# A change to a kernel

A Trainium2 kernel in raw Bass. Each change is traced through the code before it is run; then its result is given, and at the end why.

## The inputs

The reference program's inputs, by name, type and shape:

~~~text
L0_attn_x: float32 [4, 512, 512]
L0_attn_Wq: float32 [512, 2048]
L0_attn_Wk: float32 [512, 2048]
L0_attn_Wv: float32 [512, 2048]
L0_attn_Wa: float32 [512, 2048]
L0_attn_ba: float32 [2048]
L0_attn_Wb: float32 [512, 16]
L0_attn_bb: float32 [16]
L0_attn_Wg: float32 [512, 2048]
L0_attn_Wo: float32 [2048, 512]
L0_attn_cqw: float32 [2048, 1, 4]
L0_attn_cqb: float32 [2048]
L0_attn_ckw: float32 [2048, 1, 4]
L0_attn_ckb: float32 [2048]
L0_attn_cvw: float32 [2048, 1, 4]
L0_attn_cvb: float32 [2048]
L0_attn_ln_w: float32 [128]
L0_attn_ln_b: float32 [128]
L0_ffn_W_up: float32 [2048, 512]
L0_ffn_W_gate: float32 [2048, 512]
L0_ffn_W_down: float32 [512, 2048]
~~~

## The kernel

This version passes the check below. Parts that the changes do not touch are left out, as marked.

~~~python
import numpy as np
import concourse.bass as bass
from concourse import mybir
from contextlib import ExitStack
F32 = mybir.dt.float32
F32R = mybir.dt.float32r
ALU = mybir.AluOpType
ACT = mybir.ActivationFunctionType
AX = mybir.AxisListType
P = 128
B, S, HID = 4, 512, 512
NH, DV, KW = 16, 128, 4
E = 2048
HB = NH * B
CH = 32
NCH = S // CH
BL = 8
NBL = CH // BL
PAIRS = BL * (BL - 1) // 2
KT = HID // P
TOK = B * S
CT = B * CH
# ... lines 23 to 30 left out
    def sb(self, name, shape, dt=F32):
        return self.ctx.enter_context(self.nc.sbuf_tensor(f"{self.phase}_{name}", shape, dt))
    def ps(self, name):
        return self.ctx.enter_context(self.nc.psum_tensor(f"{self.phase}_{name}", [P, 512], F32))
    def sem(self, name):
        return self.ctx.enter_context(self.nc.semaphore(f"{self.phase}_{name}"))
# ... lines 37 to 41 left out
def projections(nc, x, w_mats, ba, wb, bb, conv_w, conv_b, scr):
    with ExitStack() as ctx:
# ... lines 44 to 55 left out
        outs = {n: m.sb(f"o_{n}", [P, NCH, B, CH]) for n in ("q", "k", "ng", "vt", "A", "g")}
        r_out = m.sb("r_out", [P, 2, NCH, B, NBL])
# ... lines 58 to 65 left out
        s_x = [m.sem(f"x{i}") for i in range(4)]
# ... lines 67 to 74 left out
        s_w = [m.sem(f"w{i}") for i in range(5)]
# ... lines 76 to 86 left out
        s_ng = m.sem("ng")
# ... lines 88 to 90 left out
        s_st = {n: m.sem(f"st_{n}") for n in ("q", "k", "ng", "vt", "A", "g", "r")}
# ... lines 92 to 94 left out
        st_dram = {n: scr[n].rearrange("n c h t -> c h n t") for n in outs}
        A, G = 3, 4
# ... lines 97 to 103 left out
        def _(sp):
            for i in range(NT):
                if i >= 4:
                    sp.wait_ge(s_xt, i - 3)
                sp.dma_start(x_in[:, i % 4, :, :], x_rows[i, :, :].rearrange("p (k d) -> p k d", k=KT)).then_inc(s_x[i % 4], 16)
# ... lines 109 to 118 left out
            for mat in range(5):
                sp.dma_start(w_in[:, mat, :, :], w_dram[mat][:, 0, :, :]).then_inc(s_w[mat], 16)
            sp.wait_ge(s_beta, B)
            for b in range(B):
                sp.dma_start(scr["beta"].rearrange("h (c b t) -> h b c t", b=B, t=CH)[:, b, :, :],
                             beta[:, b, :].rearrange("h (c t) -> h c t", t=CH)).then_inc(s_bst, 16)
            sp.wait_ge(s_bst, 16 * B)
            def weights(h):
                sp.wait_ge(s_wlo, 5 * h + 1)
                for mat in range(5):
                    sp.dma_start(w_in[:, mat, :, :], w_dram[mat][:, h, :, :]).then_inc(s_w[mat], 16)
            def head(h, first, left):
                if not first:
                    sp.wait_ge(s_st["ng"], 16 * h)
                sp.dma_start(outs["ng"][:, :, :, :].rearrange("p c b t -> p (c b t)"),
                             scr["beta"][h, :].partition_broadcast(P)).then_inc(s_bb, 16)
# ... lines 135 to 143 left out
                store("ng")
# ... lines 145 to 150 left out
                for i in range(2):
                    sp.dma_start(scr["r"].rearrange("i n c h b k -> i c h n (b k)")[i, :, h, :, :],
# ... lines 153 to 165 left out
        def _(pool):
# ... lines 167 to 171 left out
            at = lambda t, i: t[:, :, :].rearrange("p b (c n i) -> p i b c n", n=NBL, i=BL)[:, i]
# ... lines 173 to 177 left out
            def head(h, first):
                n = [0]
                def step(ins):
# ... lines 181 to 183 left out
                def mul(out, in0, in1, after=None):
                    if after:
                        pool.wait_ge(s_pr, N_PR * h + after)
                    return step(nc.gpsimd.tensor_tensor(out, in0, in1, ALU.mult))
# ... lines 188 to 193 left out
                step(nc.gpsimd.memset(to(tI, mid), 1.0))
                step(nc.gpsimd.tensor_copy(to(tI, mid - 1), at(av, mid - 1)))
# ... lines 196 to 198 left out
                step(nc.gpsimd.tensor_copy(to(tI, 5), at(ra, 4)))
# ... lines 200 to 202 left out
                step(nc.gpsimd.tensor_copy(to(tA, 2), at(ra, 3)))
                k = mul(to(tA, 0), to(tA, 1), at(ra, 1), k)
                step(nc.gpsimd.tensor_copy(to(tA, 4), at(av, 4)))
# ... lines 206 to 211 left out
                k = mul(rv[:, 0, :, 1:, 0:1], to(tA, 7)[:, :, :-1, NBL - 1:], to(tI, 0)[:, :, 1:, 0:1])
                for j in range(1, NBL):
                    before = rv[:, 1, :, :, j - 1:j] if j > 1 else rv[:, 0, :, :, 0:1]
                    k = mul(rv[:, 1, :, :, j:j + 1], before, rv[:, 0, :, :, j:j + 1], k)
                step(nc.gpsimd.tensor_copy(rv[:, 1, :, :, 0:1], rv[:, 0, :, :, 0:1]))
# ... lines 217 to 221 left out
        def _(act):
# ... lines 223 to 233 left out
            for mat in range(5):
                act.wait_ge(s_w[mat], 16)
# ... lines 236 to 238 left out
            def head(h, first, more):
                def split(mat):
                    if more:
                        act.wait_ge(s_w[mat], 16 * h + 32)
# ... lines 243 to 281 left out
        def _(pe):
            pe.wait_ge(s_id, 2)
            for i in range(NT):
                pe.wait_ge(s_x[i % 4], 16 * (i // 4 + 1))
# ... lines 286 to 322 left out
        def _(dve):
# ... lines 324 to 339 left out
            def scaled_v(h):
                dve.wait_ge(s_silu, 3 * h)
                dve.wait_ge(s_pr, N_PR * h)
                for b in range(B):
                    out = outs["vt"][:, :, b, :]
                    last = nc.vector.scalar_tensor_tensor(out=out, in0=tile(cv[2], b), scalar=float(DV) ** 0.5, in1=out,
                                                          op0=ALU.mult, op1=ALU.mult)
                last.then_inc(s_vt, 1)
            def head(h, first, more):
# ... lines 349 to 352 left out
                for mat in range(3):
# ... lines 354 to 363 left out
                    nc.vector.tensor_scalar(out, yy[:, :, KW - 1:], tap(KW - 1), bias, ALU.mult, ALU.add).then_inc(s_tap, 1)
                    for k in range(KW - 1):
                        dve.wait_ge(s_tap, 12 * h + KW * mat + k + 1)
                        nc.vector.scalar_tensor_tensor(out=out, in0=yy[:, :, k:k + S], scalar=tap(k), in1=out,
                                                       op0=ALU.mult, op1=ALU.add).then_inc(s_tap, 1)
# ... lines 369 to 371 left out
                for b in range(B):
                    dve.wait_ge(s_mm, TILES * h + PER_MAT * A + b + 1)
                    nc.vector.tensor_scalar(av[:, b, :], bank[PER_MAT * A + b][:, :], ba_sb[:, bass.ds(h, 1)], Z_MIN,
                                            ALU.add, ALU.max).then_inc(s_z, 1)
                split(A)
                dve.wait_ge(s_exp, h + 1)
                nc.vector.tensor_scalar(ra[:, :, :], ra[:, :, :], 1.0, None, ALU.add).then_inc(s_ra, 1)
                dve.wait_ge(s_ra, h + 1)
                dve.wait_ge(s_bb, 16 * h + 16)
                for b in range(B):
                    out = outs["ng"][:, :, b, :]
                    last = nc.vector.scalar_tensor_tensor(out=out, in0=tile(ra, b), scalar=-1.0 / DV, in1=out,
                                                          op0=ALU.mult, op1=ALU.mult)
                last.then_inc(s_ng, 1)
                split(G)
            head(0, True, True)
            with dve.Fori(1, NH - 1) as h:
                head(h, False, True)
            head(NH - 1, False, False)
            scaled_v(NH)
def recurrence(nc, scr):
    GR = HB // 4
    off = [sum(BL - 1 - i for i in range(j)) for j in range(BL)]
    HALF, QUART = HB // 2, HB // 4
    with ExitStack() as ctx:
        m = Mem(nc, ctx, "pb")
        kq = [m.sb(f"kq{i}", [P, 2, HB, CH]) for i in range(2)]
        ng = m.sb("ng", [P, HB, CH])
        rr = [m.sb(f"rr{i}", [P, 2, HB, NBL]) for i in range(2)]
        vt = m.sb("vt", [P, HB, CH])
        W = m.sb("W", [P, HB, CH])
        O = [m.sb(f"O{i}", [P, HB, CH]) for i in range(2)]
        X = m.sb("X", [P, HB, CH])
        XT = m.sb("XT", [P, GR, P])
        KTr = m.sb("KT", [P, GR, P])
        Gm = m.sb("Gm", [P, GR, 2, 4, CH])
        mask = m.sb("mask", [P, 2, 4, CH])
# ... lines 409 to 415 stand in the diff
        ps = [m.ps(f"ps{i}") for i in range(8)]
        psT, psD, wx = ps[0:2], ps[2:6], ps[6:8]
        w_of = [t[:, 0:HALF * BL].rearrange("p (h t) -> p h t", t=BL) for t in wx]
        x_of = [t[:, HALF * BL:2 * HALF * BL].rearrange("p (h t) -> p h t", t=BL) for t in wx]
        s_id = m.sem("id")
        s_mask = m.sem("mask")
        s_kq = [m.sem(f"kq{i}") for i in range(2)]
        s_ngl = m.sem("ngl")
        s_rl = [m.sem(f"rl{i}") for i in range(2)]
        s_vl = m.sem("vl")
        s_crl = m.sem("crl")
        s_cr = m.sem("cr")
        s_cw = m.sem("cw")
# ... lines 429 to 435 stand in the diff
        s_de = m.sem("de")
        s_gm = m.sem("gm")
        s_w = m.sem("w")
        s_x = m.sem("x")
        s_mul = m.sem("mul")
        s_add = m.sem("add")
        s_wv = m.sem("wv")
        s_tk = m.sem("tk")
        s_wn = m.sem("wn")
        s_rs = m.sem("rs")
        s_us = m.sem("us")
        s_os = [m.sem(f"os{i}") for i in range(2)]
        T_START, T_CH = 12, 32
        T_GRAM = [4, 9, 12, 13]
        T_KT = [22, 23, 26, 27]
        T_XT, T_XT_LAST = [0, 5, 10, 14, 18, 24, 28, 30], [0, 4, 8, 10, 12, 14, 16, 18]
# ... lines 452 to 462 stand in the diff
        flat = lambda t: t.rearrange("p h t -> p (h t)")
        window = lambda w: (slice(16 * w, 16 * w + 16), slice(max(16 * w - BL, 0), 16 * w + BL))
        solved = lambda c, n: 4 * BL * (NBL * c + n + 2)
        @block.sync
        def _(sp):
            def load(dst, name, c, sem):
                sp.dma_start(flat(dst), flat(scr[name][c, :, :, :])).then_inc(sem, 16)
            def load_kq(c, p):
                load(kq[p][:, 0, :, :], "k", c, s_kq[p])
                load(kq[p][:, 1, :, :], "q", c, s_kq[p])
                for i in range(2):
                    sp.dma_start(flat(rr[p][:, i, :, :]), scr["r"][i, c, :, :, :, :].rearrange("p h b n -> p (h b n)")).then_inc(s_rl[p], 16)
            def load_crow(c, hf):
                sp.dma_start(flat(crow[:, :, :]), scr["crow"][c, HALF * hf:HALF * (hf + 1), :].rearrange("h v -> (h v)").partition_broadcast(P)).then_inc(s_crl, 16)
            def write_gram(c, at, j):
                sp.wait_ge(s_te, at + 1 + 4)
                sp.dma_start(scr["gram"][c, 0:CH * HB * CH].rearrange("(j x) -> j x", j=CH)[:, 512 * j:512 * j + 512],
                             gst[:, j % 2, :]).then_inc(s_gw[j % 2], 16)
            def compact(c):
                for k in range(2):
                    sp.wait_ge(s_gw[k], 32 * (c + 1))
                row = HB * CH
                with nc.allow_non_contiguous_dma(reason="compaction to the pairs, once per chunk"):
                    for j in range(BL - 1):
                        first = j * row + j + 1
                        src = scr["gram"][c, first:first + NBL * (BL * row + BL)].rearrange("(n s) -> n s", n=NBL)[:, 0:row]
# ... lines 489 to 527 stand in the diff
                write_gram(0, j, j)
            load(vt[:, :, :], "vt", 0, s_vl)
# ... lines 530 to 536 stand in the diff
            load_kq(1, 1)
            sp.wait_ge(s_cw, 16)
            load_crow(0, 0)
            with sp.Fori(0, NCH // 2 - 1) as i:
                for p in range(2):
                    chunk(i * 2 + p, p, True, True)
            chunk(NCH - 2, 0, True, False)
            chunk(NCH - 1, 1, False, False)
            for p in range(2):
                sp.wait_ge(s_os[p], 8 * NCH + 16 * p)
        def over_chunks(eng, chunk):
            with eng.Fori(0, NCH // 2 - 1) as i:
                for p in range(2):
                    chunk(i * 2 + p, i, p, True)
            chunk(NCH - 2, NCH // 2 - 1, 0, True)
            chunk(NCH - 1, NCH // 2 - 1, 1, False)
        @block.gpsimd
        def _(pool):
            tt = nc.gpsimd.tensor_tensor
            make_identity(nc, pool, ident, s_id)
            nc.gpsimd.memset(warm[:, :], 1.0).then_inc(s_id, 1)
            nc.gpsimd.memset(UT[:, :, :], 0.0).then_inc(s_te, 4)
            nc.gpsimd.memset(O[1][:, :, :], 0.0).then_inc(s_os[1], 16)
            nc.gpsimd.memset(X[:, :, :], 0.0).then_inc(s_x, 4 * BL)
            nc.gpsimd.memset(tmp[:, :, :], 0.0).then_inc(s_de, 4)
            nc.gpsimd.memset(mask[:, :, :, :], 1.0).then_inc(s_mask, 1)
            pool.wait_ge(s_mask, 1)
            nc.gpsimd.affine_select(out=mask[:, :, :, :], in_=mask[:, :, :, :], compare_op=ALU.is_ge, fill=0.0, base=0,
                                    pattern=[[0, 2], [-CH, 4], [0, CH]], channel_multiplier=1).then_inc(s_mask, 1)
            pool.wait_ge(s_mask, 2)
            nc.gpsimd.affine_select(out=mask[:, 0, :, :], in_=mask[:, 0, :, :], compare_op=ALU.is_ge, fill=0.0, base=0,
                                    pattern=[[CH, 4], [1, CH]], channel_multiplier=-1).then_inc(s_mask, 1)
            rows = mask[:, 1, :, :].rearrange("p i (n t) -> p i n t", t=BL)
            nc.gpsimd.affine_select(out=rows, in_=rows, compare_op=ALU.is_ge, fill=0.0, base=BL - 1,
                                    pattern=[[CH, 4], [BL, NBL], [0, BL]], channel_multiplier=-1).then_inc(s_mask, 1)
            def masked(made, w, hf):
                pool.wait_ge(s_te, made + 4)
                for a, steps in enumerate(window(w)):
                    gm = Gm[:, 8 * hf:8 * hf + 8, a, :, steps]
                    by = mask[:, a, :, steps].unsqueeze(1).broadcast_to([P, 8, 4, steps.stop - steps.start])
                    tt(gm, gm, by, ALU.mult).then_inc(s_gm, 1)
            def decay(e):
                uu = UT[:, 8 * e:8 * e + 8, :]
                tt(uu, uu, crow[:, 8 * (e % 4):8 * (e % 4) + 8, :], ALU.mult).then_inc(s_us, 1)
            def less_v(c, at, hf):
                pool.wait_ge(s_vl, 16 * c + 16)
                pool.wait_ge(s_de, at + 4)
# ... lines 584 to 594 stand in the diff
                    for hf in range(2):
                        if n + 1 < NBL:
                            pool.wait_ge(s_tp, T_START + T_CH * c + t_xt(n, hf, more) + 2)
                            xx = X[:, HALF * hf:HALF * (hf + 1), 0:BL * (n + 1)]
                            by = rr[p][:, 0, HALF * hf:HALF * (hf + 1), n + 1:n + 2].broadcast_to([P, HALF, BL * (n + 1)])
                            tt(xx, xx, by, ALU.mult).then_inc(s_rs, 1)
                        if (n, hf) == (0, 0):
                            less_v(c, D_START + D_CH * c, 1)
                        if n == 0:
                            masked(T_START + T_CH * c + t_later(hf, more) + 2, 1, hf)
                        if 2 * n + hf in (3, 4) and more:
                            masked(T_START + T_CH * c + t_first(2 * n + hf - 3) + 2, 0, 2 * n + hf - 3)
                        if n + 1 < NBL and more:
                            if (n, hf) == (1, 0):
                                pool.wait_ge(s_crl, 32 * c + 32)
                                pool.wait_ge(s_dp, D_START + D_CH * c)
                            decay(2 + 2 * n + hf)
            pool.wait_ge(s_mask, 4)
            for hf in range(2):
                masked(8 + 2 * hf + 2, 0, hf)
            over_chunks(pool, chunk)
        @block.scalar
        def _(act):
            def copy_t(at, j, out):
                act.wait_ge(s_tp, at + j + 1)
                nc.scalar.activation(out, psT[j % 2][:, :].rearrange("p (g k) -> p g k", g=4), ACT.Copy).then_inc(s_te, 1)
            def copy_x(c, n, hf):
                act.wait_ge(s_x, 4 * BL * (NBL * c + n + 1) + 2 * BL * (hf + 1))
                nc.scalar.activation(X[:, HALF * hf:HALF * (hf + 1), BL * n:BL * (n + 1)], x_of[hf], ACT.Copy).then_inc(s_xc, 1)
            def copy_gram(at, t, j, c, fresh=False):
                if j >= 2 or not fresh:
                    act.wait_ge(s_gw[j % 2], 16 * (2 * c + j // 2))
                act.wait_ge(s_tp, at + t + 1)
                nc.scalar.activation(gst[:, j % 2, :], psT[t % 2][0:CH, :], ACT.Copy).then_inc(s_te, 1)
            def copy_key(at, first, w, hf):
                for j in range(2):
                    act.wait_ge(s_tp, at + first + j + 1)
                    src = psT[(first + j) % 2][:, :].rearrange("p (g a i t) -> p g a i t", g=4, a=2, i=4)
                    g = 8 * hf + 4 * j
                    for a, steps in enumerate(window(w)):
                        part = slice(16 - (steps.stop - steps.start), 16)
                        last = nc.scalar.activation(Gm[:, g:g + 4, a, :, steps], src[:, :, 1 - a, :, part], ACT.Copy)
                    last.then_inc(s_te, 1)
            def chunk(c, i, p, more):
                at = T_START + T_CH * c
                def copy_kt(j):
                    copy_t(at, T_KT[j], KTr[:, 4 * j:4 * j + 4, :])
                for n in range(NBL):
# ... lines 643 to 667 left out
            for j in range(4):
                act.wait_ge(s_tp, 4 + j + 1)
                nc.scalar.activation(decay_rows[:, 4 * j:4 * j + 4, :], psT[j % 2][0:HB, :].rearrange("p (c v) -> p c v", c=4), ACT.Copy).then_inc(s_te, 1)
# ... lines 671 to 674 left out
        def _(pe):
            pe.wait_ge(s_id, 3)
            def bank_t(at, j):
                pe.wait_ge(s_te, at + j + 3)
                return psT[j % 2]
            def bank_d(at, j):
                pe.wait_ge(s_de, at + j + 1)
                return psD[j % 4]
            def busy(bank, count):
                for _ in range(count):
                    nc.tensor.matmul(bank[:, :], warm[:, 0:P], warm[:, :], start=True, stop=True)
            def transposes(at, j, srcs):
                bank = bank_t(at, j)
                for q, src in enumerate(srcs):
                    last = nc.tensor.transpose(bank[:, q * P:(q + 1) * P], src, ident[:, :])
                last.then_inc(s_tp, 1)
            def gram(at, t, p, j):
                bank = bank_t(at, t)
                for q in range(16):
                    k = kq[p][:, 0, 16 * j + q, :]
                    last = nc.tensor.matmul(bank[0:CH, CH * q:CH * (q + 1)], k, k, start=True, stop=True)
                last.then_inc(s_tp, 1)
            def key_products(at, first, p, w, hf):
                for j in range(2):
                    bank = bank_t(at, first + j)
                    for q in range(4):
                        g = 8 * hf + 4 * j + q
# ... lines 702 to 713 stand in the diff
                    if FILL[2 * n + hf]:
                        busy(bank_t(at_t, t_xt(n, hf, more)), FILL[2 * n + hf])
                    pe.wait_ge(s_xc, 2 * (NBL * c + n) + hf + 1)
                    if n:
                        pe.wait_ge(s_rs, 6 * c + 2 * (n - 1) + hf + 1)
                    for j in range(2):
                        g = 8 * hf + 4 * j
                        transposes(at_t, t_xt(n, hf, more) + j, [flat(X[:, 4 * g + 4 * q:4 * g + 4 * q + 4, :]) for q in range(4)])
                def cross(n, hf):
                    kinds = 2 if n + 1 < NBL else 1
                    if n + 1 < NBL:
                        busy(bank_d(at_d, d_cross(n, hf, more)), 3)
                    pe.wait_ge(s_te, at_t + t_xt(n, hf, more) + 2 + 4)
                    pe.wait_ge(s_gm, 8 * c + 4 * min(n, 1) + 2 * hf + 2)
                    bank = bank_d(at_d, d_cross(n, hf, more))
                    for q in range(8):
                        g = 8 * hf + q
                        last = nc.tensor.matmul(bank[:, 64 * q:64 * q + 32 * kinds].rearrange("p (a i t) -> p a i t", i=4, t=BL),
                                                XT[:, g, :], Gm[:, g, 0:kinds, :, BL * n:BL * (n + 1)], start=True, stop=True)
                    last.then_inc(s_dp, 1)
                def state(r):
                    pe.wait_ge(s_te, at_t + t_xt(NBL - 1, r // 2, more) + r % 2 + 1 + 4)
                    for together in ((0, 1), (2, 3)):
                        pe.wait_ge(s_de, at_d + D_STATE[r] + together[-1] + 1)
                        banks = {i: psD[(D_STATE[r] + i) % 4] for i in together}
                        for q in range(4):
                            for i in together:
                                rows = slice(CH * i, CH * (i + 1))
                                last = nc.tensor.matmul(banks[i][:, q * P:(q + 1) * P], KTr[rows, 4 * r + q, :], XT[rows, 4 * r + q, :],
                                                        start=True, stop=True)
                                if q == 3:
                                    last.then_inc(s_dp, 1)
                def key_transposes(j):
                    transposes(at_t, T_KT[j], [flat(kq[p][:, 0, 4 * g:4 * g + 4, :]) for g in range(4 * j, 4 * j + 4)])
                for n in range(NBL if not more else NBL - 1):
                    for hf in range(2):
                        x_transposes(n, hf)
                        cross(n, hf)
                        if n == 0:
                            key_products(at_t, t_later(hf, more), p, 1, hf)
                        if not more:
                            continue
                        if n == 0:
                            if hf == 0:
                                pe.wait_ge(s_kq[1 - p], 32 * (i + p) + 32)
                            gram(at_t, T_GRAM[hf], 1 - p, hf)
                        if (n, hf) == (1, 0):
                            gram(at_t, T_GRAM[2], 1 - p, 2)
                            gram(at_t, T_GRAM[3], 1 - p, 3)
                        if (n, hf) == (1, 1):
                            key_products(at_t, t_first(0), 1 - p, 0, 0)
                        if (n, hf) == (2, 0):
                            key_products(at_t, t_first(1), 1 - p, 0, 1)
                            key_transposes(0)
                            key_transposes(1)
                        if (n, hf) == (2, 1):
                            key_transposes(2)
                            key_transposes(3)
                if more:
                    x_transposes(NBL - 1, 0)
                    busy(bank_d(at_d, D_STATE[0]), 4)
# ... lines 775 to 795 stand in the diff
                for q in range(4):
                    decays = all_decays[:, 4 * j + q, :].rearrange("p (h n) -> p h n", n=NBL)[:, :, NBL - 1]
                    last = nc.tensor.transpose(bank[0:HB, q * P:(q + 1) * P], decays, ident[:, :])
                last.then_inc(s_tp, 1)
# ... lines 800 to 806 stand in the diff
            tt = nc.vector.tensor_tensor
            blocks = lambda t: t.rearrange("p h (n t) -> p h n t", t=BL)
            groups = lambda t: t.rearrange("p (g i) t -> p g i t", i=4)
# ... lines 810 to 854 stand in the diff
                    if n + 1 < NBL:
                        rb = groups(rr[p][:, 0, hs, n + 1:n + 2]).broadcast_to([P, 8, 4, BL])
                        tt(groups(w_of[hf]), src[:, :, 1, :, :], rb, ALU.mult).then_inc(s_tk, 1)
                    oo = groups(O[p][:, hs, BL * n:BL * (n + 1)])
                    tt(oo, oo, src[:, :, 0, :, :], ALU.add).then_inc(s_de, 1)
                    if n + 1 < NBL:
                        dve.wait_ge(s_tk, 6 * c + 2 * n + hf + 1)
                        dve.wait_ge(s_wv, 2 * c + hf + 1)
                        tt(w_of[hf], w_of[hf], W[:, hs, BL * (n + 1):BL * (n + 2)], ALU.add).then_inc(s_wn, 1)
                def state(r):
                    dve.wait_ge(s_us, 8 * c + 2 * (r + 1))
# ... lines 866 to 894 stand in the diff
        m = Mem(nc, ctx, "pc")
        wo_more = [m.sb(f"wo_in{i}", [P, 4, HID]) for i in range(2)]
        wo_hi = m.sb("wo_hi", [P, NH, HID], F32R)
        wo_lo = m.sb("wo_lo", [P, NH, HID], F32R)
        o_in = [m.sb(f"o_in{i}", [P, NH, CT]) for i in range(2)]
        g_first = m.sb("g_first", [P, NH, CT])
        a_first = m.sb("a_first", [P, NH, CT])
        x_in = [m.sb(f"x_in{i}", [P, HID]) for i in range(2)]
        nrm = m.sb("nrm", [P, NH, DV])
        og = [m.sb(f"og{i}", [P, NH, CT]) for i in range(2)]
        og_hi = [m.sb(f"og_hi{i}", [P, NH, CT], F32R) for i in range(2)]
        og_lo = m.sb("og_lo", [P, NH, CT], F32R)
        lnw = m.sb("lnw", [P, 1])
        lnb = m.sb("lnb", [P, 1])
        eps = m.sb("eps", [P, 1])
        ident = m.sb("ident", [P, P])
        sums = m.sb("sums", [P, NH])
        mu = m.sb("mu", [P, NH])
        nmu = m.sb("nmu", [P, NH])
        ssq = m.sb("ssq", [P, NH])
        dev = m.sb("dev", [P, NH])
        rstd = m.sb("rstd", [P, NH])
# ... lines 917 to 931 left out
        s_x = [m.sem(f"x{i}") for i in range(2)]
# ... lines 933 to 958 left out
        def _(sp):
            flat = lambda t: t.rearrange("p h t -> p (h t)")
            def load(dst, name, c, sem):
                sp.dma_start(flat(dst[:, :, :]), flat(scr[name][c, :, :, :])).then_inc(sem, 16)
            def load_x(c, p):
                for b in range(B):
                    sp.dma_start(x_in[p][b * CH:(b + 1) * CH, :], x.rearrange("b (c t) d -> c b t d", t=CH)[c, b, :, :]).then_inc(s_x[p], 16)
# ... lines 966 to 1011 left out
        def _(pool):
# ... lines 1013 to 1017 left out
            def scaled(c, i, p):
                pool.wait_ge(s_o[p], 16 * i + 16)
                pool.wait_ge(s_a[p], 16 * i + 16)
                nc.gpsimd.tensor_tensor(o_in[p][:, :, :], o_in[p][:, :, :], a_in[p], ALU.mult).then_inc(s_oa, 1)
# ... lines 1022 to 1124 left out
        def _(dve):
            dve.wait_ge(s_c, 33)
            def means(c):
                for j in range(4):
                    dve.wait_ge(s_t, 4 * c + j + 1)
                    nc.vector.tensor_reduce(sums[:, 4 * j:4 * j + 4], ps[j][:, :].rearrange("p (h v) -> p h v", h=4), AX.X, ALU.add).then_inc(s_sum, 1)
                dve.wait_ge(s_sum, 4 * c + 4)
                nc.vector.tensor_scalar(nmu[:, :], sums[:, :], -1.0 / DV, None, ALU.mult).then_inc(s_mu, 1)
                nc.vector.tensor_scalar(mu[:, :], sums[:, :], 1.0 / DV, None, ALU.mult).then_inc(s_mu, 1)
            def normal(c, first=False):
# ... lines 1135 to 1137 left out
                nc.vector.tensor_tensor(shift[:, :], nmu[:, :], rstd[:, :], ALU.mult).then_inc(s_shift, 1)
                for j in range(2, 4):
                    for h in range(4 * j, 4 * j + 4):
                        last = nc.vector.tensor_scalar(nrm[:, h, :], ps[j][:, (h % 4) * P:(h % 4 + 1) * P], mu[:, h:h + 1], rstd[:, h:h + 1],
                                                       ALU.subtract, ALU.mult)
                    last.then_inc(s_nv, 1)
            def gate(c, i, p):
                dve.wait_ge(s_g[p], 16 * i + 16)
                for j in range(4):
                    dve.wait_ge(s_ev, 4 * c + j + 1)
                    nc.vector.tensor_tensor(four(og[p], j), four(og[p], j), g_in[p][:, 4 * j:4 * j + 4, :].rearrange("p h t -> p (h t)"), ALU.mult).then_inc(s_gm, 1)
# ... lines 1149 to 1152 left out
            def residual(c, i, p):
                dve.wait_ge(s_p, c + 1 + 2)
                dve.wait_ge(s_x[p], 64 * i + 64)
                dve.wait_ge(s_st, c + 1)
                nc.vector.tensor_tensor(rs[:, :], ps[6 + p][:, :], x_in[p][:, :], ALU.add).then_inc(s_r, 1)
                dve.wait_ge(s_r, c + 1 + 2)
                nc.vector.bn_stats(bn[:, :], rs[:, :]).then_inc(s_bn, 1)
                nc.vector.tensor_tensor(res[:, bass.ds(c, 1), :], ps[6 + p][:, :].unsqueeze(1), x_in[p][:, :].unsqueeze(1), ALU.add).then_inc(s_res, 1)
# ... lines 1161 to 1195 left out
def ternary(nc, mats, tern, scales):
    NP = E * HID // P // HID
    COUNT = float(E * HID)
    with ExitStack() as ctx:
# ... lines 1200 to 1211 left out
        s_w = [[m.sem(f"w{i}_{j}") for j in range(4)] for i in range(2)]
# ... lines 1213 to 1224 left out
        def _(sp):
            for i in range(3):
                for j in range(4):
# ... lines 1228 to 1230 left out
                    sp.dma_start(w[i % 2][:, 4 * j:4 * j + 4, :], part_in).then_inc(s_w[i % 2][j], 16)
# ... lines 1232 to 1236 left out
        def _(act):
            def absolute(i, j):
                act.wait_ge(s_w[i % 2][j], 16 * (i // 2 + 1))
# ... lines 1240 to 1268 left out
        def _(dve):
            for i in range(3):
                dve.wait_ge(s_abs, 4 * i + 4)
                nc.vector.tensor_reduce(tot[:, i:i + 1], part[:, i, :], AX.X, ALU.add).then_inc(s_tot, 1)
                dve.wait_ge(s_sum, i + 1)
                nc.vector.tensor_scalar(scales[:, i:i + 1], ps[i % 2][:, 0:1], 1.0 / COUNT, 1e-8, ALU.mult, ALU.add).then_inc(s_sc, 1)
                dve.wait_ge(s_sc, 3 * i + 1)
                nc.vector.tensor_scalar(half[:, i, 0:1], scales[:, i:i + 1], 0.5, None, ALU.mult).then_inc(s_sc, 1)
                nc.vector.tensor_scalar(half[:, i, 1:2], scales[:, i:i + 1], -0.5, None, ALU.mult).then_inc(s_sc, 1)
# ... lines 1278 to 1291 left out
def feed_forward(nc, tern, scales, res, stat, out):
    EB = E // 512
    with ExitStack() as ctx:
# ... lines 1295 to 1448 left out
        def _(dve):
# ... lines 1450 to 1455 left out
            def x1(c, p):
                nc.vector.tensor_scalar(x1s[p][:, :], tile(res, c), stat[:, bass.ds(c, 1), 0:1].rearrange("p o d -> p (o d)"),
                                        rstd[:, bass.ds(c, 1)], ALU.subtract, ALU.mult).then_inc(s_x1, 1)
# ... lines 1459 to 1461 left out
            def hidden(c, e):
                dve.wait_ge(s_si, EB * c + e + 1)
                nc.vector.scalar_tensor_tensor(out=hid[e % 2][:, :], in0=ps[2 * (e % 2) + 1][:, :], scalar=scales[:, 1:2], in1=sil[e % 2][:, :],
                                               op0=ALU.mult, op1=ALU.mult).then_inc(s_h, 1)
# ... lines 1466 to 1468 left out
            def output(c, i, p):
# ... lines 1470 to 1472 left out
                nc.vector.scalar_tensor_tensor(out=ys[p][:, :], in0=ps[6][:, :], scalar=scales[:, 2:3], in1=x1s[p][:, :],
                                               op0=ALU.mult, op1=ALU.add).then_inc(s_r, 1)
# ... lines 1475 to 1502 left out
            def last_norm(c, p):
# ... lines 1504 to 1506 left out
                nc.vector.tensor_scalar(ys[p][:, :], ys[p][:, :], mv[:, 0:1], rs[:, 0:1], ALU.subtract, ALU.mult).then_inc(s_y, 1)
# ... lines 1508 to 1517 left out
def layer(nc, x, Wq, Wk, Wv, Wa, ba, Wb, bb, Wg, Wo, cqw, cqb, ckw, ckb, cvw, cvb, ln_w, ln_b, W_up, W_gate, W_down, out):
    scr = {n: nc.dram_tensor(f"scratch_{n}", (NCH, P, NH, CT), F32, kind="Internal").ap() for n in ("q", "k", "ng", "vt", "A", "g", "o")}
    scr["beta"] = nc.dram_tensor("scratch_beta", (NH, TOK), F32, kind="Internal").ap()
    scr["r"] = nc.dram_tensor("scratch_r", (2, NCH, P, NH, B, NBL), F32, kind="Internal").ap()
    scr["crow"] = nc.dram_tensor("scratch_crow", (NCH, HB, P), F32, kind="Internal").ap()
    scr["gram"] = nc.dram_tensor("scratch_gram", (NCH, (BL - 1) * HB * CH + NBL * (BL * HB * CH + BL)), F32, kind="Internal").ap()
    scr["pairs"] = nc.dram_tensor("scratch_pairs", (NCH, NBL, HB, PAIRS), F32, kind="Internal").ap()
    projections(nc, x, [Wq, Wk, Wv, Wa, Wg], ba, Wb, bb, [cqw, ckw, cvw], [cqb, ckb, cvb], scr)
    recurrence(nc, scr)
    with ExitStack() as ctx:
# ... lines 1528 to 1530 left out
        attention_out(nc, x, Wo, ln_w, ln_b, scr, res, stat)
# ... lines 1532 to 1553 left out
~~~

## The check

Each version is built for the chip and then run in the instruction-level simulator with its race detector on. The run must end, and the outputs must be finite and agree with the reference within bounds. A version can fail by a data race, a semaphore race, a deadlock, NaN or inf, wrong values, a read of memory that it has not written, or a refusal by the build. The simulator fills memory that was never written with NaN and refuses most reads of bytes that still belong to an earlier tile.

## Change 1, to the kernel above

~~~diff
--- before.py
+++ after.py
@@ -409,7 +409,7 @@
         crow = m.sb("crow", [P, HALF, P])
         UT = m.sb("UT", [P, HB, P])
         gst = m.sb("gst", [CH, 2, 512])
-        gb = [m.sb(f"gb{i}", [P, HB, PAIRS]) for i in range(2)]
+        gb = [m.sb(f"gb{i}", [P, HB, PAIRS]) for i in range(NBL)]
         tmp = m.sb("tmp", [P, HB, BL - 1])
         ident = m.sb("ident", [P, P])
         warm = m.sb("warm", [P, 512], mybir.dt.bfloat16)
@@ -429,7 +429,7 @@
         s_xc = m.sem("xc")
         s_gw = [m.sem(f"gw{i}") for i in range(2)]
         s_gc = m.sem("gc")
-        s_gb = [m.sem(f"gb{i}") for i in range(2)]
+        s_gb = [m.sem(f"gb{i}") for i in range(NBL)]
         s_tp = m.sem("tp")
         s_te = m.sem("te")
         s_dp = m.sem("dp")
@@ -452,11 +452,11 @@
         t_xt = lambda n, hf, more: (T_XT if more else T_XT_LAST)[2 * n + hf]
         t_later = lambda hf, more: 2 + (5 if more else 4) * hf
         t_first = lambda hf: 16 + 4 * hf
-        D_START, D_CH = 8, 32
-        d_cross = lambda n, hf, more: 14 + 9 * hf if n == NBL - 1 and more else 2 * n + hf
-        D_STATE = [6, 10, 15, 19]
-        d_s = lambda j: 24 + j
-        FILL = [0, 0, 0, 2, 2, 0, 6, 8]
+        D_START, D_CH = 10, 32
+        d_cross = lambda n, hf, more: 26 + hf if n == NBL - 1 and more else 2 * n + hf
+        D_STATE = [6, 10, 14, 18]
+        d_s = lambda j: 22 + j if j < 4 else 24 + j
+        FILL = [6, 0, 0, 2, 2, 0, 6, 10]
         all_decays = Gm[:, :, :, :, :].rearrange("p g a i t -> p (g a i t)").rearrange("p (c x) -> p c x", c=NCH)
         decay_rows = crow[0:HB, 0:NCH, :]
         block = ctx.enter_context(nc.Block())
@@ -489,39 +489,39 @@
                         sp.dma_start(scr["pairs"][c, :, :, off[j]:off[j + 1]],
                                      src.rearrange("n (h t) -> n h t", t=CH)[:, :, 0:BL - 1 - j]).then_inc(s_gc, 16)
             def load_gb(c, n):
-                sp.dma_start(flat(gb[n % 2][:, :, :]), scr["pairs"][c, n, :, :].rearrange("h k -> (h k)").partition_broadcast(P)).then_inc(s_gb[n % 2], 16)
+                sp.dma_start(flat(gb[n][:, :, :]), scr["pairs"][c, n, :, :].rearrange("h k -> (h k)").partition_broadcast(P)).then_inc(s_gb[n], 16)
             def chunk(c, p, more, more2):
                 at = T_START + T_CH * c
                 if more:
                     write_gram(c + 1, at + T_GRAM[0], 0)
-                sp.wait_ge(s_x, solved(c, 0))
-                load_gb(c, 2)
-                if more:
                     write_gram(c + 1, at + T_GRAM[1], 1)
                     sp.wait_ge(s_us, 8 * c + 4)
                     load_crow(c, 1)
                     write_gram(c + 1, at + T_GRAM[2], 2)
                     write_gram(c + 1, at + T_GRAM[3], 3)
                     compact(c + 1)
-                sp.wait_ge(s_x, solved(c, 1))
-                load_gb(c, 3)
-                if more:
-                    sp.wait_ge(s_gc, 16 * (BL - 1) * (c + 2))
                     sp.wait_ge(s_wv, 2 * c + 2)
                     load(vt[:, :, :], "vt", c + 1, s_vl)
+                    sp.wait_ge(s_gc, 16 * (BL - 1) * (c + 2))
+                    for n in range(2):
+                        sp.wait_ge(s_x, solved(c, n))
+                        load_gb(c + 1, n)
                 if more2:
                     sp.wait_ge(s_us, 8 * (c + 1))
                     load_crow(c + 1, 0)
                 if more:
                     sp.wait_ge(s_x, solved(c, 2))
-                    load_gb(c + 1, 0)
+                    load_gb(c + 1, 2)
+                if more2:
+                    sp.wait_ge(s_tp, at + T_KT[3] + 1)
+                    sp.wait_ge(s_wn, 6 * c + 6)
+                    load_kq(c + 2, p)
+                if more:
                     sp.wait_ge(s_x, solved(c, 3))
                     load(ng[:, :, :], "ng", c + 1, s_ngl)
-                    load_gb(c + 1, 1)
+                    load_gb(c + 1, 3)
                 sp.wait_ge(s_de, D_START + D_CH * c + d_cross(NBL - 1, 1, more) + 1 + 4)
                 sp.dma_start(flat(scr["o"][c, :, :, :]), flat(O[p][:, :, :])).then_inc(s_os[p], 16)
-                if more2:
-                    load_kq(c + 2, p)
             load_kq(0, 0)
             sp.dma_start(all_decays, scr["r"][1, :, :, :, :, :].rearrange("c p h b n -> p c (h b n)")).then_inc(s_cr, 16)
             for j in range(4):
@@ -530,7 +530,7 @@
             compact(0)
             load(ng[:, :, :], "ng", 0, s_ngl)
             sp.wait_ge(s_gc, 16 * (BL - 1))
-            for n in range(2):
+            for n in range(NBL):
                 load_gb(0, n)
             sp.wait_ge(s_te, 8 + 4)
             sp.dma_start(scr["crow"].rearrange("c h v -> h c v"), decay_rows).then_inc(s_cw, 16)
@@ -584,11 +584,11 @@
                 ww = W[:, HALF * hf:HALF * (hf + 1), BL:]
                 tt(ww, ww, vt[:, HALF * hf:HALF * (hf + 1), BL:], ALU.subtract).then_inc(s_wv, 1)
             def chunk(c, i, p, more):
-                less_v(c, D_START + D_CH * c - 4, 0)
+                less_v(c, D_START + D_CH * c - 6, 0)
                 pool.wait_ge(s_rl[p], 32 * i + 32)
                 if more:
                     pool.wait_ge(s_crl, 32 * c + 16)
-                    pool.wait_ge(s_dp, D_START + D_CH * c - 4)
+                    pool.wait_ge(s_dp, D_START + D_CH * c - 6)
                     decay(0)
                     decay(1)
                 for n in range(NBL):
@@ -702,12 +702,12 @@
                         last = nc.tensor.matmul(bank[:, q * P:(q + 1) * P].rearrange("p (a i t) -> p a i t", a=2, i=4),
                                                 flat(kq[p][:, 0, 4 * g:4 * g + 4, :]), kq[p][:, :, 4 * g:4 * g + 4, 16 * w:16 * w + 16], start=True, stop=True)
                     last.then_inc(s_tp, 1)
-            def state_products(at, d, p, j):
+            def state_products(at, d, p, j, by=1):
                 bank = bank_d(at, d)
                 for q in range(8):
                     last = nc.tensor.matmul(bank[:, 64 * q:64 * q + 64].rearrange("p (a t) -> p a t", a=2), UT[:, 8 * j + q, :],
                                             kq[p][:, :, 8 * j + q, :], start=True, stop=True)
-                last.then_inc(s_dp, 1)
+                last.then_inc(s_dp, by)
             def chunk(c, i, p, more):
                 at_t, at_d = T_START + T_CH * c, D_START + D_CH * c
                 def x_transposes(n, hf):
@@ -775,21 +775,24 @@
                     state(0)
                     x_transposes(NBL - 1, 1)
                     state(1)
+                    busy(bank_t(at_t, T_CH), 2)
+                    state(2)
+                    busy(bank_t(at_t, T_CH), 2)
+                    state(3)
+                    busy(bank_t(at_t, T_CH), 2)
+                    pe.wait_ge(s_de, at_d + D_STATE[1] + 4 + 4)
+                    for j in range(4):
+                        state_products(at_d, d_s(j), 1 - p, j)
                     cross(NBL - 1, 0)
-                    state(2)
-                    busy(bank_t(at_t, T_CH), 3)
-                    state(3)
                     cross(NBL - 1, 1)
-                    for r in range(4):
-                        pe.wait_ge(s_de, at_d + D_STATE[r] + 4 + 4)
-                        state_products(at_d, d_s(2 * r), 1 - p, 2 * r)
-                        state_products(at_d, d_s(2 * r + 1), 1 - p, 2 * r + 1)
+                    for j in range(4, 8):
+                        state_products(at_d, d_s(j), 1 - p, j)
             pe.wait_ge(s_kq[0], 32)
             for j in range(4):
                 gram(0, j, 0, j)
             pe.wait_ge(s_te, 4)
             for j in range(4):
-                state_products(0, j, 0, j)
+                state_products(D_START - D_CH, d_s(j), 0, j, 3 if j == 3 else 1)
             pe.wait_ge(s_cr, 16)
             for j in range(NCH // 4):
                 bank = bank_t(0, 4 + j)
@@ -800,7 +803,7 @@
             for hf in range(2):
                 key_products(0, 8 + 2 * hf, 0, 0, hf)
             for j in range(4, 8):
-                state_products(0, j, 0, j)
+                state_products(D_START - D_CH, d_s(j), 0, j)
             over_chunks(pe, chunk)
         @block.vector
         def _(dve):
@@ -810,45 +813,45 @@
             def tile(at, j):
                 dve.wait_ge(s_dp, at + j + 1)
                 return psD[j % 4]
-            def start(at, d, c, p, hf):
+            def start(at, d, c, p, hf, by=1):
                 for j in range(4):
                     src = tile(at, d + j)[:, :].rearrange("p (h a t) -> p h a t", h=8, a=2)
                     hs = slice(HALF * hf + 8 * j, HALF * hf + 8 * j + 8)
                     cr = rr[p][:, 1, hs, :].unsqueeze(3).broadcast_to([P, 8, NBL, BL])
                     tt(w_of[hf][:, 8 * j:8 * j + 8, :], src[:, :, 0, 0:BL], rr[p][:, 1, hs, 0:1].broadcast_to([P, 8, BL]), ALU.mult)
                     tt(blocks(W[:, hs, :])[:, :, 1:, :], blocks(src[:, :, 0, :])[:, :, 1:, :], cr[:, :, 1:, :], ALU.mult)
-                    tt(blocks(O[p][:, hs, :]), blocks(src[:, :, 1, :]), cr, ALU.mult).then_inc(s_de, 1)
+                    tt(blocks(O[p][:, hs, :]), blocks(src[:, :, 1, :]), cr, ALU.mult).then_inc(s_de, by if j == 3 else 1)
                 dve.wait_ge(s_vl, 16 * c + 16)
                 dve.wait_ge(s_de, at + d + 4 + 4)
                 tt(w_of[hf], w_of[hf], vt[:, HALF * hf:HALF * (hf + 1), 0:BL], ALU.subtract).then_inc(s_w, 1)
+            def solve(c, n, hf):
+                m28 = 28 * (NBL * c + n) + 14 * hf
+                x0 = 4 * BL * (NBL * c + n + 1) + 2 * BL * hf
+                if n == 0:
+                    dve.wait_ge(s_w, 2 * c + hf + 1)
+                else:
+                    dve.wait_ge(s_wn, 6 * c + 2 * (n - 1) + hf + 1)
+                dve.wait_ge(s_gb[n], 16 * (c + 1))
+                quarters = [(q, slice(QUART * q, QUART * (q + 1)), slice(QUART * (2 * hf + q), QUART * (2 * hf + q + 1))) for q in range(2)]
+                ws, xs = w_of[hf], x_of[hf]
+                for t in range(BL):
+                    step = BL * n + t
+                    w = BL - 1 - t
+                    for q, qs, hs in quarters:
+                        if t:
+                            dve.wait_ge(s_add, m28 + 2 * (t - 1) + q + 1)
+                        tt(xs[:, qs, t], ng[:, hs, step], ws[:, qs, t], ALU.mult).then_inc(s_x, 1)
+                    if not w:
+                        break
+                    for q, qs, hs in quarters:
+                        dve.wait_ge(s_x, x0 + 2 * t + q + 1)
+                        tt(tmp[:, hs, 0:w], gb[n][:, hs, off[t]:off[t] + w], xs[:, qs, t:t + 1].broadcast_to([P, QUART, w]),
+                           ALU.mult).then_inc(s_mul, 1)
+                    for q, qs, hs in quarters:
+                        dve.wait_ge(s_mul, m28 + 2 * t + q + 1)
+                        tt(ws[:, qs, t + 1:BL], ws[:, qs, t + 1:BL], tmp[:, hs, 0:w], ALU.add).then_inc(s_add, 1)
             def chunk(c, i, p, more):
                 at = D_START + D_CH * c
-                def solve(n, hf):
-                    m28 = 28 * (NBL * c + n) + 14 * hf
-                    x0 = 4 * BL * (NBL * c + n + 1) + 2 * BL * hf
-                    if n == 0:
-                        dve.wait_ge(s_w, 2 * c + hf + 1)
-                    else:
-                        dve.wait_ge(s_wn, 6 * c + 2 * (n - 1) + hf + 1)
-                    dve.wait_ge(s_gb[n % 2], 16 * (2 * c + n // 2 + 1))
-                    quarters = [(q, slice(QUART * q, QUART * (q + 1)), slice(QUART * (2 * hf + q), QUART * (2 * hf + q + 1))) for q in range(2)]
-                    ws, xs = w_of[hf], x_of[hf]
-                    for t in range(BL):
-                        step = BL * n + t
-                        w = BL - 1 - t
-                        for q, qs, hs in quarters:
-                            if t:
-                                dve.wait_ge(s_add, m28 + 2 * (t - 1) + q + 1)
-                            tt(xs[:, qs, t], ng[:, hs, step], ws[:, qs, t], ALU.mult).then_inc(s_x, 1)
-                        if not w:
-                            break
-                        for q, qs, hs in quarters:
-                            dve.wait_ge(s_x, x0 + 2 * t + q + 1)
-                            tt(tmp[:, hs, 0:w], gb[n % 2][:, hs, off[t]:off[t] + w], xs[:, qs, t:t + 1].broadcast_to([P, QUART, w]),
-                               ALU.mult).then_inc(s_mul, 1)
-                        for q, qs, hs in quarters:
-                            dve.wait_ge(s_mul, m28 + 2 * t + q + 1)
-                            tt(ws[:, qs, t + 1:BL], ws[:, qs, t + 1:BL], tmp[:, hs, 0:w], ALU.add).then_inc(s_add, 1)
                 def cross(n, hf):
                     src = tile(at, d_cross(n, hf, more))[:, :].rearrange("p (g a i t) -> p g a i t", g=8, a=2, i=4)
                     hs = slice(HALF * hf, HALF * (hf + 1))
@@ -866,29 +869,30 @@
                     for i in range(4):
                         uu = UT[:, 16 * r:16 * r + 16, :].rearrange("p (q i) v -> p q i v", i=4)[:, :, i, :]
                         tt(uu, uu, tile(at, D_STATE[r] + i)[:, :].rearrange("p (q v) -> p q v", q=4), ALU.add).then_inc(s_de, 1)
-                dve.wait_ge(s_ngl, 16 * c + 16)
+                start(at, -4, c, p, 1)
                 for n in range(NBL):
                     for hf in range(2):
-                        if (n, hf) == (0, 1):
-                            start(at, -4, c, p, 1)
                         if n:
                             cross(n - 1, hf)
-                        solve(n, hf)
+                        if n or hf:
+                            solve(c, n, hf)
                 if not more:
                     cross(NBL - 1, 0)
                     cross(NBL - 1, 1)
                     return
-                state(0)
-                state(1)
-                cross(NBL - 1, 0)
-                state(2)
-                state(3)
-                cross(NBL - 1, 1)
+                for r in range(4):
+                    state(r)
                 dve.wait_ge(s_rl[1 - p], 32 * (i + p) + 32)
                 dve.wait_ge(s_os[1 - p], 16 * (i + 1))
                 start(at, d_s(0), c + 1, 1 - p, 0)
+                dve.wait_ge(s_ngl, 16 * c + 32)
+                solve(c + 1, 0, 0)
+                cross(NBL - 1, 0)
+                cross(NBL - 1, 1)
             dve.wait_ge(s_rl[0], 32)
-            start(0, 0, 0, 0, 0)
+            start(D_START - D_CH, d_s(0), 0, 0, 0, 3)
+            dve.wait_ge(s_ngl, 16)
+            solve(0, 0, 0)
             over_chunks(dve, chunk)
 def attention_out(nc, x, wo, ln_w, ln_b, scr, res, stat):
     with ExitStack() as ctx:
~~~

### Trace

1. Diff in order.
 - `gb`, `s_gb`: 2 become `NBL` = 4.
 - Constants: `D_START` 10, last crosses at 26/27, `D_STATE` [6,10,14,18], `d_s` 22..25 and 28..31, new `FILL`.
 - Sync: waits removed or moved; vt, `gb` and ng loads reordered; `load_kq(c+2,p)` now precedes the O store. All four `gb` are loaded at startup.
 - Pool: offset -4 becomes -6.
 - PE: `by` argument, states before crosses, the last crosses between the two halves of state products, fillers on `bank_t(at_t, T_CH)`.
 - DVE: `start(...,1)` opens the chunk; `solve(c+1,0,0)` moves into the tail of chunk c, before the last crosses.

2. Space. Bytes per partition: kq 32768, ng 8192, rr 4096, vt 8192, W 8192, O 16384, X 8192, XT 8192, KT 8192, Gm 16384, mask 1024, crow 16384, UT 32768, gst 4096, gb 4·7168 = 28672, tmp 1792, ident 512, warm 1024. The sum is 205056. The Trainium skill's SBUF page gives about 208 KiB usable, so about 7,800 remain.

3. Do the D indices cover each slot once and in order? PE issues crosses 0..5, states 6..21, `d_s` 22..25, crosses 26 and 27, then `d_s` 28..31: 32 tiles. DVE evacuates 28..31 of the previous chunk, then 0..5, 6..21, 22..25, 26, 27. Same order, and `j % 4` agrees since 32 is a multiple of 4. The last chunk uses crosses 6 and 7 and nothing more.

4. Startup has no tiles 26/27. Base is 10-32 = -22. The first four products raise `s_dp` to 1, 2, 3, 6; the next four reach 10 = `D_START`. DVE's `by` = 3 takes `s_de` from the memset's 4 through 5, 6, 7 to 10, then 11..14. `start` waits for -22+22+8 = 8, which only the last increment can meet. PE tile 28 (bank 0) waits for 7, the evacuation of tile 24 (bank 0). Tile 29 waits for 8, which tile 25's evacuation meets; tiles 30 and 31 wait for 9 and 10, after tiles 22 and 23 left banks 2 and 3. The indexing holds.

5. Steady PSUM reuse. Tile j waits `s_de >= at+j+1`, which is the evacuation of tile j-4. Tile 26 needs 22 gone, 27 needs 23, 30 needs 26, 31 needs 27. State 0's second pair waits at+10, tile 5. The new fillers wait `s_te >= at+35`, tile 30 copied out of `psT[0]`. `FILL[0]` waits for at+3, tile -2 of the same bank. No bank is written while read.

6. Is UT complete when multiplied? `pe.wait_ge(s_de, at_d + D_STATE[1] + 4 + 4)` is at+18, tile 13: states 0 and 1, so UT 0..31, which j = 0..3 read. For j = 4, the tile 28 wait at+29 lies past tile 21. Pool `decay(0)` waits `s_dp >= 32c+4`; tiles up to 25 of chunk c-1 give 10+32(c-1)+26 = 32c+4. For c = 0, 4 is met by the jump to 6. Decays 4..7 wait 10+32c, all products. All closed.

7. `less_v(c, D_START+32c-6, 0)` waits 32c+8. After tile 25 of chunk c-1, `s_de` is 4+10+32(c-1)+26 = 32c+8, so W's first half is written. The second half waits 32c+14, tile 31.

8. May vt c+1 overwrite vt c while DVE subtracts `vt[..., 0:BL]` in `start(at,-4,c,p,1)`? The removed `s_x` wait used to cover this, and `s_wv >= 2c+2` alone does not: pool may finish before that DVE subtraction. But sync first passes `write_gram(c + 1, at + T_GRAM[2], 2)`, waiting for tile 12's copy. PE issues tile 12 after `x_transposes(1, 0)`, which needs `s_xc` of block 1, hence `s_x` from `solve(c,1,0)`. DVE reaches that after `solve(c,0,1)` waited `s_w >= 2c+2`, the subtraction's own increment. Closed by that chain.

9. Early `load_kq(c+2,p)`. The last read of `kq[p]` is `key_transposes(3)`, tile 27; `s_tp >= at+28` covers it. DVE's last read of `rr[p]` is `cross(2,1)`, covered by `s_wn >= 6c+6`. Pool's last read is the X scaling at (2,1), counted by `s_rs`, and PE waits for that only before tile 30, later than tile 27. Is it open? Sync, also under `more2`, has already passed `s_us >= 8(c+1)`, whose last increment is `decay(7)`, issued after that scaling on pool. The skill's GPSIMD page says each core starts the next instruction after its own share and completion joins all eight, so `decay(7)` complete implies the scaling complete. Closed. Waits on the old values of `s_kq[p]` and `s_rl[p]` have passed by then.

10. `gb`. `load_gb(c+1,n)` follows `solved(c,n)` = 32(4c+n+2): the initial 32 plus every product through block n, whose last ones follow waits on `s_add`. `s_gc >= 112(c+2)` covers the compaction. `s_gb[n]` has one DMA per chunk; `solve` waits 16(c+1). For c = 0 all four come from startup; for c = 15 from chunk 14, where `more` is true.

11. `solve(c+1,0,0)` early. ng c+1 loads after `solved(c,3)`; DVE waits 16c+32. It writes `x_of[0]`, the bank ACT read for `copy_x(c,3,0)`; the preceding `start` needed tile 22, issued after PE waited for that `s_xc`. ACT's later copy into X follows this `s_x`, after both final transpose sets. `s_x`, `s_mul` and `s_add` keep their order: 14 multiplications per solve. The late `cross(3,*)` adds into `O[p]`, while `start` wrote `O[1-p]` after `s_os[1-p] >= 16(i+1)`. XT and Gm columns 24..31 change only after chunk c+1's PE work.

12. Cycle? Sync's store waits for `s_de` 32c+42 (tile 27), which needs DVE past `solve(c+1,0,0)`. Its ng, `gb[0]`, vt and rr loads all sit earlier in sync's stream. Those wait only on grams, decays, `s_wn` and chunk c's solves. PE tiles 22..25 need only state evacuations; tile 26 needs tile 22, whose evacuation waits on the previous chunk's O store. In the last chunk, 10+32c+7+5 matches 4+10+32c+8. No cycle appears. The ACT chunk body is left out; its T indices do not change.

13. The riskiest new access is the early write of `rr[p]` beside pool's scaling, closed by `sp.wait_ge(s_us, 8 * (c + 1))`. Next is vt, closed through tile 12's `s_te`. All counts agree, so a pass is forecast.

Verdict before the run: it passes the check (chance of passing: 88 in 100).

### Result

The version passed the check. It also gave the right result on a Trainium2 chip.

## Why change 1 passed

A near version deadlocked:

~~~text
DeadlockException: Deadlock detected!
simulate(): machine quiescent with 9 timeline(s) still parked — deadlock:
  Core 0: PE waits for ACT, ACT waits for DVE, DVE waits for SP, SP waits for PL, PL waits for PE.
  The program has branches, so an instruction said to be still to come may never run.
  Core 0: PE is stuck at I-3589 (RegisterAlu, just before kernel.py:689): pb_xc (Sem152) is 4 and must be >= 5. ACT I-2537 (Activation, kernel.py:623) adds 1 on each pass of its loop, and ACT is stuck in that loop at I-2655; 31 more instructions would add to it.
[cut]
~~~

From that version to this one:

~~~diff
--- before.py
+++ after.py
@@ -832,5 +832,5 @@
                 else:
                     dve.wait_ge(s_wn, 6 * c + 2 * (n - 1) + hf + 1)
-                dve.wait_ge(s_gb[n], 16 * (2 * c + n // 2 + 1))
+                dve.wait_ge(s_gb[n], 16 * (c + 1))
                 quarters = [(q, slice(QUART * q, QUART * (q + 1)), slice(QUART * (2 * hf + q), QUART * (2 * hf + q + 1))) for q in range(2)]
                 ws, xs = w_of[hf], x_of[hf]
~~~

The easiest place to break is the DVE wait on the pair buffers. With `gb[n % 2]`, each semaphore received two loads per chunk, so `16 * (2 * c + n // 2 + 1)` was the right count. With `s_gb[n]`, each semaphore receives one load per chunk: four come from `for n in range(NBL)` at startup, and each later chunk gets one per block. The rule, taken from the code, is that a wait may ask only for increments that do not depend on passing that wait. `dve.wait_ge(s_gb[n], 16 * (c + 1))` keeps to it.

The near version kept the old count. At c = 0, blocks 0 and 1 ask for 16, but block 2 asks for 32. The second 16 comes from `load_gb(1, 2)`, behind `solved(0, 2)` = 128, which needs the very solve that is blocked.

The message fits: `pb_xc` is 4, so blocks 0 and 1 were copied, and PE needs 5 for block 2, half 0. ACT waits for that solve's `s_x`, and DVE waits for SP. SP is likely at `sp.wait_ge(s_us, 8 * (c + 1))`, pool likely before `decay(6)`, waiting for PE's block 2 transposes. The message names the engines but not these waits.

The early reload of `rr[p]` is closed by `s_us`, and that of vt by tile 12's `s_te`.

The trace in hindsight. The forecast was right. Step 10 decided it: one DMA per chunk on each `s_gb[n]`, matched by 16(c+1), with the first four loads at startup. Step 12 is false in "Those wait only on grams, decays, `s_wn` and chunk c's solves": sync also passes `s_wv >= 2c+2` before the vt load and `s_tp >= at+28` before the ng load. Both are met by work of chunk c that does not need these loads, so no cycle follows. The pass agrees with steps 8, 9 and 11 on the early vt and `rr[p]` reloads and the early solve. Step 12 rested partly on the left-out ACT chunk body; the simulator run found no deadlock there.

To carry over. When a ring of buffers with one semaphore per slot changes its slot count, recount the loads each semaphore receives per trip and rework every wait on it. Then check that no wait asks for a load issued only after the work behind that wait.
